# A change to a kernel

A Trainium2 kernel in raw Bass. Each change is traced through the code before it is run; then its result is given, and at the end why.

## The inputs

The reference program's inputs, by name, type and shape:

~~~text
L0_attn_x: float32 [16, 512, 128]
L0_attn_Wq: float32 [128, 128]
L0_attn_bq: float32 [128]
L0_attn_Wk: float32 [128, 128]
L0_attn_bk: float32 [128]
L0_attn_Wv: float32 [128, 128]
L0_attn_bv: float32 [128]
L0_attn_Wo: float32 [128, 128]
L0_attn_norm_w: float32 [8]
L0_ffn_in_proj_w: float32 [384, 128]
L0_ffn_in_proj_b: float32 [384]
L0_ffn_out_proj_w: float32 [128, 128]
L0_ffn_out_proj_b: float32 [128]
L0_ffn_ln1_g: float32 [128]
L0_ffn_ln1_b: float32 [128]
L0_ffn_ln2_g: float32 [128]
L0_ffn_ln2_b: float32 [128]
L0_ffn_wg: float32 [128, 8]
L0_ffn_w1: float32 [8, 128, 512]
L0_ffn_b1: float32 [8, 512]
L0_ffn_w2: float32 [8, 512, 128]
L0_ffn_b2: float32 [8, 128]
~~~

## The kernel

This version passes the check below. Parts that the changes do not touch are left out, as marked.

~~~python
from contextlib import ExitStack
import numpy as np
import concourse.bass as bass
from concourse import mybir
ALU = mybir.AluOpType
ACT = mybir.ActivationFunctionType
F32 = mybir.dt.float32
BF16 = mybir.dt.bfloat16
AX = mybir.AxisListType.X
P = 128
D = 128
LB, NS = 16, 512
TT = 4
NB = LB * NS // (TT * P)
# ... lines 15 to 20 left out
E, FF = 8, 512
# ... lines 22 to 25 left out
class Batch:
    def __init__(self, i, off):
        self.i, self.off = i, off
    def next(self, n=1):
        return Batch(self.i, self.off + n)
    def prev(self):
        return Batch(self.i, self.off - 1)
    @property
    def number(self):
        return self.i * 2 + self.off
    @property
    def parity(self):
        return self.off % 2
class Signal:
    def __init__(self, sem, per):
        self.sem, self.per = sem, per
    def by(self, b, n=None):
        const = b.off * self.per + (self.per if n is None else n) + 1
# ... lines 44 to 121 left out
        squared = squared_attention_and_experts(nc, t, bank, everything)
        program(nc, lasting.enter_context(nc.Block()), prep, soft, squared)
def program(nc, block, prep, soft, squared):
    Turn, TURNS, AHEAD, LAST = squared.Turn, squared.TURNS, squared.AHEAD, squared.LAST
    two = range(2)
    b0 = Batch(0, 0)
    IN_LOOP = (NB - 4) // 2
    after_loop = [Batch(0, o) for o in range(2 * IN_LOOP + 1, NB + 1)]
    LASTB = NB // 2 - 1
    def T(name):
        return Turn(b0, AHEAD, name)
    @block.sync
    def _(sp):
        soft.load(Batch(0, 0))
        soft.load(Batch(0, 1))
        start(sp, [*soft.signals, *squared.signals])
        for o in range(2, 6):
            soft.load(Batch(0, o))
        with sp.Fori(0, NB // 2 - 3) as i:
            for o in two:
                soft.load(Batch(i, o + 6))
                soft.store(Batch(i, o))
        for o in two:
            squared.load_x(Batch(0, o))
        for o in range(NB - 6, NB):
            soft.store(Batch(0, o))
        squared.turn_strips(b0)
        soft.all_stored()
        for o in two:
# ... lines 151 to 158 stand in the diff
        for o in two:
            squared.store(Batch(LASTB, o))
        squared.all_stored()
    @block.tensor
    def _(pe):
        prep.first_in(pe)
        soft.zeros_in(pe)
        prep.pe_column()
        soft.pe_step(Batch(0, -3))
        soft.pe_step(Batch(0, -2))
        soft.pe_step(Batch(0, -1))
        prep.rest_in(pe)
        prep.pe_experts()
        soft.pe_step(b0)
        with pe.Fori(0, IN_LOOP) as i:
            for o in (1, 2):
                soft.pe_step(Batch(i, o))
        s13, s14, s15, s16 = after_loop
        soft.pe_step(s13)
        soft.k_bank_free(pe)
        squared.pe_xT(b0, T("xT'"))
        soft.pe_step(s14)
        soft.v_s_banks_free(pe)
        for c in range(TT):
            squared.pe_qkv(b0, c, T(f"qkv'{c}"))
        soft.pe_step(s15)
        soft.pe_step(s16)
        prep.tables_in(pe)
        squared.pe_turn_qk(b0, 0, T("q'"))
        squared.pe_turn_qk(b0, 1, T("k'"))
        squared.pe_y1T(b0, T("y1T'"))
        squared.pe_logits(b0, T("lg'"))
        squared.pe_rank(b0, T("rank'"))
# ... lines 192 to 200 stand in the diff
        prep.act_loads()
        act.preload_act_table_set("natural_log_exp_and_others")
        prep.first_in(act)
        soft.zeros_in(act)
        for o in range(-3, 1):
            soft.act_step(Batch(0, o))
        with act.Fori(0, IN_LOOP) as i:
            for o in (1, 2):
                soft.act_step(Batch(i, o))
        squared.zeros_in(act)
        s13, s14, s15, s16 = after_loop
        soft.act_step(s13)
        squared.act_xT(b0, T("xT'"))
        soft.act_step(s14)
        squared.act_square_qk(b0)
        soft.act_step(s15)
        squared.act_rsqrt(b0)
        soft.act_step(s16)
        squared.act_double(b0)
        squared.act_qT(b0, T("q'"))
        squared.act_kg(b0, T("k'"))
        squared.act_vm(b0)
        squared.act_y1T(b0, T("y1T'"))
# ... lines 224 to 232 stand in the diff
        zero = pool.to_reg(0.0)
        prep.pool_fill()
        soft.pool_zero()
        soft.zeros_in(pool)
        soft.pool_step(Batch(0, -3))
        soft.pool_step(Batch(0, -2))
        squared.pool_zero()
        soft.pool_step(Batch(0, -1))
        prep.rest_in(pool)
        soft.pool_step(b0)
        with pool.Fori(0, IN_LOOP) as i:
            for o in (1, 2):
                soft.pool_step(Batch(i, o))
        s13, s14, s15, s16 = after_loop
        squared.pool_rstd(b0)
        soft.pool_step(s13)
        soft.pool_step(s14)
        soft.pool_step(s15)
        squared.pool_newton(b0)
# ... lines 252 to 264 stand in the diff
    def _(dve):
        prep.dve_zero()
        soft.zeros_in(dve)
        prep.first_in(dve)
        soft.dve_step(Batch(0, -3))
        prep.dve_column()
        soft.dve_step(Batch(0, -2))
        soft.dve_step(Batch(0, -1))
        prep.rest_in(dve)
        prep.dve_tables()
        prep.dve_experts()
        soft.dve_step(b0)
        with dve.Fori(0, IN_LOOP) as i:
            for o in (1, 2):
                soft.dve_step(Batch(i, o))
        s13, s14, s15, s16 = after_loop
        squared.dve_stats(b0)
        soft.dve_step(s13)
        squared.dve_xn(b0)
        soft.dve_step(s14)
        for c in range(TT):
            squared.dve_qkv(b0, c, T(f"qkv'{c}"))
        soft.dve_step(s15)
        squared.dve_ms(b0)
        prep.tables_in(dve)
        squared.dve_qn(b0)
        squared.dve_swap(b0)
        soft.dve_step(s16)
        squared.dve_rope(b0)
        squared.dve_qm(b0)
        squared.dve_zero_scores()
        squared.dve_gate(b0, T("lg'"))
# ... lines 297 to 312 stand in the diff
    opT, mexp, cpad, rope, nw, b2m, trig, b1T = (m[k] for k in ("opT", "mexp", "cpad", "rope", "nw", "b2m", "trig", "b1T"))
    pe, act, pool, dve = nc.tensor, nc.scalar, nc.gpsimd, nc.vector
    FC = FF // P
    sb, sem = m["sb"], m["sem"]
    w1T = sb("w1T", [P, E, FC, D])
    w2 = sb("w2", [P, E, FC, D])
    b1pad = sb("b1pad", [P, E, FC, TT * E])
    c32 = sb("c32", [TT * E, D])
    B_PB, B_C, B_M = bank[5], bank[5], bank[6:8]
    first_loaded, rest_loaded, experts_loaded = sem("first_loaded"), sem("rest_loaded"), sem("experts_loaded")
    b1pad_zeroed, rope_ready, b1pad_ready, pb_full, pb_ready = (
        sem(n) for n in ("b1pad_zeroed", "rope_ready", "b1pad_ready", "pb_full", "pb_ready"))
    m_full, m_read, c_full, c_ready, cpad_ready = (
        sem(n) for n in ("m_full", "m_read", "c_full", "c_ready", "cpad_ready"))
    early, *rest = m["loads"]
    rest += [(m["upper"][:], t["c_upper"]), (b2m[:], t["b2m"])]
    def act_loads():
        act.dma_start(*early).then_inc(first_loaded, 16)
        for to, src in rest:
            act.dma_start(to, src).then_inc(rest_loaded, 16)
        for e in range(0, E, 2):
            act.dma_start(w1T[:, e:e + 2], t["w1T"][:, e:e + 2]).then_inc(experts_loaded, 16)
            act.dma_start(w2[:, e:e + 2], t["w2"][:, e:e + 2]).then_inc(experts_loaded, 16)
# ... lines 336 to 393 left out
    phase = Phase()
    phase.act_loads = act_loads
    phase.first_in = first_in
    phase.rest_in = rest_in
    phase.pool_fill = pool_fill
    phase.pe_column = pe_column
    phase.dve_column = dve_column
    phase.pe_experts = pe_experts
    phase.dve_zero = dve_zero
    phase.dve_tables = dve_tables
    phase.dve_experts = dve_experts
    phase.tables_in = tables_in
    return phase
def softmax_attention(nc, t, bank, m):
# ... lines 408 to 422 left out
    xT = [sb(f"xT{i}", [P, TT * P]) for i in two]
# ... lines 424 to 448 left out
    s = {n: sig("a_" + n, per) for n, per in dict(
        stats=TT, mv=TT, veps=1, rstd=1, mr=1, nb=1, xn=TT, xT_full=1, xT=1, xb=1, q_full=1, q=1, k_full=1, k=HB, v_full=1, v=1,
# ... lines 451 to 467 left out
    def turn_x(b):
        pe.wait_ge(s["xn"].sem, s["xn"].by(b))
        pe.wait_ge(s["xT"].sem, s["xT"].by(b.prev()))
# ... lines 471 to 473 left out
    def project_qk(b):
        pe.wait_ge(s["xT"].sem, s["xT"].by(b))
        pe.wait_ge(s["q"].sem, s["q"].by(b.prev()))
        nc.tensor.matmul(B_Q[:], ipT[:, 0:D], xT[b.parity][:], start=True, stop=True).then_inc(s["q_full"].sem, 1)
        pe.wait_ge(s["k"].sem, s["k"].by(b.prev()))
        nc.tensor.matmul(B_K[:], ipT[:, D:2 * D], xT[b.parity][:], start=True, stop=True).then_inc(s["k_full"].sem, 1)
    def project_v(b):
        pe.wait_ge(s["v"].sem, s["v"].by(b.prev()))
        for c in range(TT):
            last = nc.tensor.matmul(B_V[:, c * D:(c + 1) * D], xT[b.parity][:, c * P:(c + 1) * P],
# ... lines 484 to 526 left out
    def copy_xT(b):
# ... lines 528 to 530 left out
        nc.scalar.activation(xT[b.parity][:], B_XT[:], ACT.Copy).then_inc(s["xT"].sem, 1)
    def copy_qk(b):
        act.wait_ge(s["q_full"].sem, s["q_full"].by(b))
        act.wait_ge(s["sc_full"].sem, s["sc_full"].by(b.prev()))
        nc.scalar.activation(qT[:], B_Q[:], ACT.Identity, bias=bcol[:, 0:1]).then_inc(s["q"].sem, 1)
        act.wait_ge(s["k_full"].sem, s["k_full"].by(b))
        for h in range(HB):
            r = slice(32 * h, 32 * h + 32)
            nc.scalar.activation(kTm[r, h, :], B_K[r, :], ACT.Identity, bias=bcol[r, 1:2]).then_inc(s["k"].sem, 1)
# ... lines 540 to 551 left out
    def norm(b):
        act.wait_ge(s["nb"].sem, s["nb"].by(b))
        act.wait_ge(s["xT_full"].sem, s["xT_full"].by(b.prev()))
        for c in range(TT):
            nc.scalar.activation(xn[:, c, :], xs[b.parity][:, c, :], ACT.Identity, bias=nb[:, c:c + 1],
                                 scale=rstd[:, c:c + 1]).then_inc(s["xn"].sem, 1)
    def norm1(b):
        act.wait_ge(s["nb1"].sem, s["nb1"].by(b))
        act.wait_ge(s["yg"].sem, s["yg"].by(b.prev()))
        for c in range(TT):
            nc.scalar.activation(yn[:, c, :], B_Y[b.parity][:, c * D:(c + 1) * D], ACT.Identity, bias=nb1[:, c:c + 1],
# ... lines 563 to 637 left out
    def copy_xb(b):
        dve.wait_ge(s["xT"].sem, s["xT"].by(b))
        dve.wait_ge(s["y_full"].sem, s["y_full"].by(b.next(-2)))
        nc.vector.tensor_scalar(xb[b.parity][:], xT[b.parity][:], pbcol[:], None, ALU.add).then_inc(s["xb"].sem, 1)
# ... lines 642 to 696 left out
    phase = Phase()
    phase.signals = [*s.values(), zeroed, *stored]
    phase.load = load
    phase.store = store
    phase.all_stored = all_stored
    phase.pe_step = pe_step
    phase.act_step = act_step
    phase.pool_step = pool_step
    phase.dve_step = dve_step
    phase.pool_zero = pool_zero
    phase.zeros_in = zeros_in
    phase.banks_free = banks_free
    phase.k_bank_free = k_bank_free
    phase.v_s_banks_free = v_s_banks_free
    phase.memory_free = memory_free
    return phase
def squared_attention_and_experts(nc, t, bank, m):
# ... lines 714 to 729 left out
    y1T = [sb(f"y1T{i}", [P, TT * P]) for i in two]
# ... lines 731 to 750 left out
    xT = sb("b_xT", [P, TT * P])
    qkv = [sb(f"qkv{i}", [P, TT, 3 * D]) for i in two]
    ms, lnv, r0, va, ra, rb, rc, rr = (sb(n, [P, TT, H2]) for n in ("ms", "lnv", "r0", "va", "ra", "rb", "rc", "rr"))
    zT = sb("zT", [P, TT * P])
    lg = sb("lg", [P, TT, E])
    top = sb("top", [P, TT])
    sh = sb("sh", [P, TT, E])
    ge = sb("ge", [P, TT, E])
    gs = sb("gs", [P, TT])
    gr = sb("gr", [P, TT])
    pick = sb("pick", [P, TT, E])
    best = sb("best", [P, TT])
    oh = sb("oh", [P, TT, E])
    ohb = sb("ohb", [P, TT, E], BF16)
    loc = sb("loc", [P, TT, E])
    keep = sb("keep", [P, TT, E])
    w = [sb(f"w{i}", [P, TT, E]) for i in two]
    wT = sb("wT", [TT * E, P])
    stats2, mv2, rstd2 = sb("stats2", [P, TT, 6]), sb("mv2", [P, TT, 2]), sb("rstd2", [P, TT])
    S_BANKS, G_BANKS, ST_A, ST_B, B_Z = bank[0:2], bank[2:5], bank[5], bank[6], bank[7]
    x_loaded = [sem(f"b_x_loaded{i}") for i in two]
    y_loaded = [sem(f"b_y_loaded{i}") for i in two]
    stored = [Signal(sem(f"b_stored{i}"), 0) for i in two]
    passed = sem("passed")
    zeroed = Signal(sem("b_zeroed"), 1)
    scores_zero = sem("scores_zero")
    alone = sem("b_alone")
    s = {n: Signal(sem("b_" + n), per) for n, per in dict(
        stats=TT, mv=TT, veps=1, rstd=1, xn=TT, xxn=1, res=1, xT=1, qkv=TT, qkv_used=1, vm=2 * TT, vrev=64, sq=1, ms=1, lnv=1, r0=1,
        va=1, ra=1, rb=1, rc=1, rr=1, qn=1, t1=TT, t2=2, qr=1, qd=2, qT=1, qm=GA, kg=GA, q_used=1,
        fk=TT - 1, fq=TT - 1, fqT=2 * (TT - 1), st_full=TT - 1, state=2 * (TT - 1),
# ... lines 782 to 789 stand in the diff
    MOVED = {"xT'": ("xT", 1, 1), "q'": ("qT", 1, 1), "k'": ("kg", GA, 1), "y1T'": ("y1T", 1, 1), "lg'": ("lg", 1, 1),
             "rank'": ("carry", 1, 1), "wT": ("wT", 1, 0), "bias": ("ym", 1, 0), "out": ("zo", 1, 0)}
    MOVED.update({f"qkv'{c}": ("qkv", c + 1, 1) for c in range(TT)})
    MOVED.update({f"fq{c}{h}": ("fqT", 2 * c - 1 + (h == "b"), 0) for c in range(1, TT) for h in "ab"})
    MOVED.update({f"y{c}{h}": ("acc", E * c + E // 2 * (1 + (h == "b")), 0) for c in range(TT) for h in "ab"})
    assert len(TURNS) % len(G_BANKS) == 0
    class Turn:
        def __init__(self, b, names, name):
            k = names.index(name)
            self.to = G_BANKS[k % len(G_BANKS)]
            if names is AHEAD:
                self.full = k + 1
            else:
                self.full = b.i * (2 * len(TURNS)) + b.off * len(TURNS) + len(AHEAD) + k + 1
            k -= len(G_BANKS)
            if names is AHEAD:
                before, of = (names[k], b.prev()) if k >= 0 else (TURNS[k], b.prev().prev())
            else:
                before, of = (names[k], b) if k >= 0 else (TURNS[k], b.prev())
            signal, n, ahead = MOVED[before]
            self.prior = s[signal]
            self.moved = self.prior.by(of.next() if ahead else of, n)
    xv = x.rearrange("b (c p) d -> b p c d", p=P)
    yv = y1_dram.rearrange("b (c p) d -> b p c d", p=P)
    ov = out.rearrange("b (c p) d -> b p c d", p=P)
    LASTB = NB // 2 - 1
    def turn_strips(b):
        sp.wait_ge(s["qkv"].sem, s["qkv"].by(b))
        for r in range(P // ST):
            a, z = ST * r, P - ST * (r + 1)
            sp.dma_start(vrev[z:z + ST, :, :], qkv[b.parity][a:a + ST, :, 2 * D + D // 2:3 * D]).then_inc(s["vrev"].sem, 16)
    def load_x(b):
        if not (isinstance(b.i, int) and b.number < 2):
            sp.wait_ge(s["res"].sem, s["res"].by(b.prev().prev()))
        sp.dma_start(xs[b.parity][:], xv[b.number]).then_inc(x_loaded[b.parity], 16)
# ... lines 825 to 834 left out
    def pe_xT(b, turn):
        pe.wait_ge(s["xn"].sem, s["xn"].by(b))
        pe.wait_ge(turn.prior.sem, turn.moved)
        to = turn.to
        for c in range(TT):
            last = nc.tensor.transpose(to[:, c * P:(c + 1) * P], xn[:, c, :], ident[:])
        last.then_inc(passed, 1)
    def pe_qkv(b, c, turn):
        pe.wait_ge(s["xT"].sem, s["xT"].by(b))
        pe.wait_ge(turn.prior.sem, turn.moved)
        to = turn.to
        nc.tensor.matmul(to[:, 0:3 * D], xT[:, c * P:(c + 1) * P], wqkvT[:], start=True, stop=True).then_inc(passed, 1)
    def pe_turn_qk(b, which, turn):
        pe.wait_ge(s["qr"].sem, s["qr"].by(b))
        pe.wait_ge(turn.prior.sem, turn.moved)
        to = turn.to
        for c in range(TT):
            last = nc.tensor.transpose(to[:, c * P:(c + 1) * P], qr[:, c, which * D:(which + 1) * D], ident[:])
        last.then_inc(passed, 1)
# ... lines 854 to 879 left out
    def pe_state(b, c):
# ... lines 881 to 885 left out
        for k in range(FB):
            to = ST_A[:, k * P:(k + 1) * P] if k < 4 else ST_B[:, 0:P]
            last = nc.tensor.matmul(to, fk[c % 2][:].rearrange("p h o i -> p (h o i)")[:, k * P:(k + 1) * P],
                                    qkv[b.parity][:, c, 2 * D:3 * D], start=(c == 0 and k in (0, 4)), stop=(c == TT - 2),
# ... lines 890 to 916 left out
    def pe_y1T(b, turn):
        pe.wait_ge(y_loaded[b.parity], b.i * 16 + 16 * (b.off // 2 + 1))
        pe.wait_ge(turn.prior.sem, turn.moved)
        to = turn.to
        for c in range(TT):
            last = nc.tensor.transpose(to[:, c * P:(c + 1) * P], y1[b.parity][:, c, :], ident[:])
        last.then_inc(passed, 1)
    def pe_logits(b, turn):
        pe.wait_ge(s["y1T"].sem, s["y1T"].by(b))
        pe.wait_ge(turn.prior.sem, turn.moved)
        to = turn.to
        for c in range(TT):
            last = nc.tensor.matmul(to[:, c * E:(c + 1) * E], y1T[b.parity][:, c * P:(c + 1) * P], wg[:], start=True, stop=True)
# ... lines 930 to 939 left out
            last = nc.tensor.matmul(to[:, TT * E:(TT + 1) * E], ones[:], o2[:, c * E:(c + 1) * E], start=False, stop=(c == TT - 1),
                                    skip_group_check=True)
        last.then_inc(passed, 1)
    def pe_wT(b, turn):
        pe.wait_ge(s["w"].sem, s["w"].by(b))
        pe.wait_ge(turn.prior.sem, turn.moved)
        to = turn.to
        nc.tensor.transpose(to[0:TT * E, 0:P], w[b.parity][:].rearrange("p c e -> p (c e)"), ident[:]).then_inc(passed, 1)
    def pe_expert(b, c, half, turn):
        pe.wait_ge(turn.prior.sem, turn.moved)
        to = turn.to
        nc.tensor.matmul(to[:], y1T[b.parity][:, c * P:(c + 1) * P], mexp[:, half * 512:(half + 1) * 512], start=True, stop=True)\
            .then_inc(passed, 1)
    def pe_bias(b, turn):
        pe.wait_ge(s["wT"].sem, s["wT"].by(b))
        pe.wait_ge(turn.prior.sem, turn.moved)
        to = turn.to
        for c in range(TT):
            last = nc.tensor.matmul(to[:, c * D:(c + 1) * D], wT[:], cpad[:, c, :], start=True, stop=True)
        last.then_inc(passed, 1)
    def pe_body(b, names):
        def T(name):
            return Turn(b, names, name)
# ... lines 963 to 996 stand in the diff
        pe_values(b, 2)
        pe_expert(b, 2, 1, T("y2b"))
# ... lines 999 to 1011 stand in the diff
        act.wait_ge(passed, turn.full)
        src = turn.to
        act.wait_ge(s["qkv"].sem, s["qkv"].by(b.prev()))
        nc.scalar.activation(xT[:], src[:], ACT.Copy).then_inc(s["xT"].sem, 1)
    def act_vm(b):
        act.wait_ge(s["qkv"].sem, s["qkv"].by(b))
        act.wait_ge(s["vrev"].sem, s["vrev"].by(b))
        for c in range(TT):
            for rev in two:
                to = bass.AP(vm[b.parity], (c * HA + rev * HA // 2) * 32, [[TT * HA * 32, P], [GA * 32, GA // 2], [32 + DA, GA], [1, DA]])
                src = vrev[:, c, :] if rev else qkv[b.parity][:, c, 2 * D:2 * D + D // 2]
                nc.scalar.activation(to, src.rearrange("p (g j d) -> p g j d", g=GA // 2, j=GA), ACT.Copy).then_inc(s["vm"].sem, 1)
    def act_square_qk(b):
        act.wait_ge(s["qkv"].sem, s["qkv"].by(b))
        act.wait_ge(s["ms"].sem, s["ms"].by(b.prev()))
        nc.scalar.activation(sq[:].rearrange("p c h d -> p c (h d)"), qkv[b.parity][:, :, 0:2 * D], ACT.Square).then_inc(s["sq"].sem, 1)
    def act_rsqrt(b):
        act.wait_ge(s["ms"].sem, s["ms"].by(b))
        act.wait_ge(s["rr"].sem, s["rr"].by(b.prev()))
        nc.scalar.activation(lnv[:], ms[:], ACT.Ln, bias=eps[:], scale=1.0 / DA).then_inc(s["lnv"].sem, 1)
        act.wait_ge(s["lnv"].sem, s["lnv"].by(b))
        nc.scalar.activation(r0[:], lnv[:], ACT.Exp, scale=-0.5).then_inc(s["r0"].sem, 1)
    def act_double(b):
# ... lines 1035 to 1061 left out
        for k, turn in enumerate(turns):
# ... lines 1063 to 1068 left out
            wide = 4 if k == 0 else FB - 4
            nc.scalar.activation(fqT[(c + 1) % 2][:, 4 * k:4 * k + wide, :].rearrange("p k q -> p (k q)"), src[:, 0:wide * P],
                                 ACT.Copy).then_inc(s["fqT"].sem, 1)
    def act_zT(b, c):
        act.wait_ge(s["z_full"].sem, s["z_full"].by(b, c + 1))
        act.wait_ge(s["zo"].sem, s["zo"].by(b.prev()))
        nc.scalar.activation(zT[:, c * P:(c + 1) * P], B_Z[:, 0:P], ACT.Copy).then_inc(s["z"].sem, 1)
    def act_y1T(b, turn):
        act.wait_ge(passed, turn.full)
        src = turn.to
        act.wait_ge(s["acc"].sem, s["acc"].by(b.prev().prev()))
        nc.scalar.activation(y1T[b.parity][:], src[:], ACT.Copy).then_inc(s["y1T"].sem, 1)
    def act_gate(b):
        act.wait_ge(s["sh"].sem, s["sh"].by(b))
        act.wait_ge(s["gs"].sem, s["gs"].by(b.prev()))
        nc.scalar.activation(ge[:], sh[:], ACT.Exp).then_inc(s["ge"].sem, 1)
    def act_wT(b, turn):
        act.wait_ge(passed, turn.full)
        src = turn.to
        act.wait_ge(s["ym"].sem, s["ym"].by(b.prev()))
        nc.scalar.activation(wT[:], src[0:TT * E, 0:P], ACT.Copy).then_inc(s["wT"].sem, 1)
    def act_body(b, names):
        def T(name):
            return Turn(b, names, name)
# ... lines 1093 to 1111 stand in the diff
        if more:
            act_rsqrt(n)
            act_gate(n)
        act_square(b, 3, 0)
        if more:
            act_vm(n)
        act_zT(b, 2)
# ... lines 1119 to 1128 stand in the diff
            pool.sem_inc(alone, 1)
            half, rev = n // 2, n % 2
            g = half + 2 * rev
            heads = pat[c % 2][:, g * GA:(g + 1) * GA, :]
            if rev:
                last = nc.gpsimd.tensor_tensor(heads, heads, revmask[:].unsqueeze(1).broadcast_to([P, GA, P]), ALU.mult)
            else:
                last = nc.gpsimd.affine_select(out=heads, in_=heads, compare_op=ALU.is_ge, fill=zero, base=0,
                                               pattern=[[0, GA], [1, P]], channel_multiplier=-1)
            last.then_inc(s["masked"].sem, 1)
    def pool_rstd(b):
        pool.wait_ge(s["mv"].sem, s["mv"].by(b))
        pool.wait_ge(s["xn"].sem, s["xn"].by(b.prev()))
        nc.gpsimd.tensor_tensor(rstd[:], mv[:, :, 1], lneps[:], ALU.add).then_inc(s["veps"].sem, 1)
        pool.wait_ge(s["veps"].sem, s["veps"].by(b))
        nc.gpsimd.tensor_tensor(rstd[:], rstd[:], mhalf[:], ALU.pow).then_inc(s["rstd"].sem, 1)
    def pool_newton(b):
        pool.wait_ge(s["ms"].sem, s["ms"].by(b))
        pool.sem_inc(alone, 1)
        nc.gpsimd.tensor_scalar(va[:], ms[:], 1.0 / DA, RMS_EPS, ALU.mult, ALU.add).then_inc(s["va"].sem, 1)
        pool.wait_ge(s["r0"].sem, s["r0"].by(b))
        nc.gpsimd.tensor_tensor(ra[:], r0[:], r0[:], ALU.mult).then_inc(s["ra"].sem, 1)
        pool.wait_ge(s["va"].sem, s["va"].by(b))
        pool.wait_ge(s["ra"].sem, s["ra"].by(b))
        nc.gpsimd.tensor_tensor(rb[:], ra[:], va[:], ALU.mult).then_inc(s["rb"].sem, 1)
        pool.wait_ge(s["rb"].sem, s["rb"].by(b))
        pool.sem_inc(alone, 1)
        nc.gpsimd.tensor_scalar(rc[:], rb[:], -0.5, 1.5, ALU.mult, ALU.add).then_inc(s["rc"].sem, 1)
        pool.wait_ge(s["rc"].sem, s["rc"].by(b))
        pool.wait_ge(s["qn"].sem, s["qn"].by(b.prev()))
        nc.gpsimd.tensor_tensor(rr[:], rc[:], r0[:], ALU.mult).then_inc(s["rr"].sem, 1)
    def pool_cos(b):
        pool.wait_ge(s["qn"].sem, s["qn"].by(b))
        pool.wait_ge(s["qr"].sem, s["qr"].by(b.prev()))
        for c in range(TT):
            nc.gpsimd.tensor_tensor(t1[:, c], qn[:, c], rope[:, 0, c, :].unsqueeze(1).broadcast_to([P, H2, DA]), ALU.mult).then_inc(s["t1"].sem, 1)
    def pool_rstd2(b):
        pool.wait_ge(s["mv2"].sem, s["mv2"].by(b))
        pool.wait_ge(s["z2"].sem, s["z2"].by(b.prev()))
        nc.gpsimd.tensor_tensor(rstd2[:], mv2[:, :, 1], lneps[:], ALU.add).then_inc(s["veps2"].sem, 1)
        pool.wait_ge(s["veps2"].sem, s["veps2"].by(b))
        nc.gpsimd.tensor_tensor(rstd2[:], rstd2[:], mhalf[:], ALU.pow).then_inc(s["rstd2"].sem, 1)
    def pool_gain(b):
# ... lines 1172 to 1183 stand in the diff
        pool_mask(b, 1, zero)
# ... lines 1185 to 1190 stand in the diff
        for i in two:
            nc.gpsimd.memset(vm[i][:], 0.0)
            last = nc.gpsimd.memset(kg[i][:], 0.0)
        last.then_inc(zeroed.sem, 1)
    def zeros_in(eng):
        eng.wait_ge(zeroed.sem, zeroed.by(Batch(0, 0)))
    def dve_zero_scores():
        for i in two:
            nc.vector.memset(S_BANKS[i][:], 0.0).then_inc(scores_zero, 1)
    def scores_zeroed(eng):
        eng.wait_ge(scores_zero, 2)
    def dve_stats(b):
        dve.wait_ge(x_loaded[b.parity], b.i * 16 + 16 * (b.off // 2 + 1))
        dve.wait_ge(s["veps"].sem, s["veps"].by(b.prev()))
        for c in range(TT):
            nc.vector.bn_stats(stats[:, c, :], xs[b.parity][:, c, :]).then_inc(s["stats"].sem, 1)
        dve.wait_ge(s["stats"].sem, s["stats"].by(b))
        dve.sem_inc(alone, 1)
        for c in range(TT):
            nc.vector.bn_aggr(mv[:, c, :], stats[:, c, :]).then_inc(s["mv"].sem, 1)
    def dve_xn(b):
        dve.wait_ge(s["rstd"].sem, s["rstd"].by(b))
        dve.wait_ge(s["xT"].sem, s["xT"].by(b.prev()))
        dve.wait_ge(s["xxn"].sem, s["xxn"].by(b.prev()))
        for c in range(TT):
            nc.vector.tensor_scalar(xn[:, c, :], xs[b.parity][:, c, :], mv[:, c, 0:1], rstd[:, c:c + 1],
                                    ALU.subtract, ALU.mult).then_inc(s["xn"].sem, 1)
# ... lines 1218 to 1224 left out
    def dve_qkv(b, c, turn):
        dve.wait_ge(passed, turn.full)
        src = turn.to
        if c == 0:
            dve.wait_ge(s["z_full"].sem, s["z_full"].by(b.prev().prev()))
            dve.wait_ge(s["qr"].sem, s["qr"].by(b.prev().prev()))
        nc.vector.tensor_tensor(qkv[b.parity][:, c, :], src[:, 0:3 * D], bqkv[:], ALU.add).then_inc(s["qkv"].sem, 1)
# ... lines 1232 to 1235 left out
    def dve_qn(b):
        dve.wait_ge(s["rr"].sem, s["rr"].by(b))
        dve.wait_ge(s["qr"].sem, s["qr"].by(b.prev()))
        nc.vector.tensor_tensor(qn[:], qkv[b.parity][:, :, 0:2 * D].rearrange("p c (h d) -> p c h d", d=DA),
# ... lines 1240 to 1252 left out
    def dve_qm(b):
        dve.wait_ge(s["qT"].sem, s["qT"].by(b))
        dve.wait_ge(s["pat"].sem, s["pat"].by(b.prev().prev()))
        for j in range(GA):
            nc.vector.tensor_scalar(qm[b.parity][:, j, :], qT[:], jmask[:, j:j + 1], None, ALU.mult).then_inc(s["qm"].sem, 1)
# ... lines 1258 to 1264 left out
    def dve_fk(b, c):
        dve.wait_ge(s["qd"].sem, s["qd"].by(b))
        if c == 2:
            dve.wait_ge(s["st_full"].sem, s["st_full"].by(b, 1))
        else:
            dve.wait_ge(s["st_full"].sem, s["st_full"].by(b.prev()))
        features(fk[c % 2], b, c, 1).then_inc(s["fk"].sem, 1)
    def dve_fq(b, c):
        dve.wait_ge(s["qd"].sem, s["qd"].by(b))
        if c == 3:
            dve.wait_ge(s["fqT"].sem, s["fqT"].by(b, 2))
        else:
            dve.wait_ge(s["fqT"].sem, s["fqT"].by(b.prev()))
        features(fq[(c + 1) % 2], b, c, 0).then_inc(s["fq"].sem, 1)
    def dve_state(b, c):
        dve.wait_ge(s["st_full"].sem, s["st_full"].by(b, c + 1))
        if c == 2:
            dve.wait_ge(s["z_full"].sem, s["z_full"].by(b, 2))
        else:
            dve.wait_ge(s["z_full"].sem, s["z_full"].by(b.prev()))
        nc.vector.tensor_tensor(state[c % 2][:, 0:4, :], ST_A[:].rearrange("p (k d) -> p k d", k=4), featw[:, 0:4, :], ALU.mult)\
            .then_inc(s["state"].sem, 1)
        nc.vector.tensor_tensor(state[c % 2][:, 4, :], ST_B[:, 0:P], featw[:, 4, :], ALU.mult).then_inc(s["state"].sem, 1)
    def dve_gate(b, turn):
# ... lines 1289 to 1291 left out
        nc.vector.tensor_copy(lg[:].rearrange("p c e -> p (c e)"), src[:, 0:TT * E]).then_inc(s["lg"].sem, 1)
        dve.wait_ge(s["lg"].sem, s["lg"].by(b))
        nc.vector.tensor_reduce(top[:], lg[:], AX, ALU.max).then_inc(s["top"].sem, 1)
        dve.wait_ge(s["top"].sem, s["top"].by(b))
        dve.wait_ge(s["ge"].sem, s["ge"].by(b.prev()))
        nc.vector.tensor_tensor(sh[:], lg[:], top[:].unsqueeze(2).broadcast_to([P, TT, E]), ALU.subtract).then_inc(s["sh"].sem, 1)
# ... lines 1298 to 1310 left out
        nc.vector.reciprocal(gr[:], gs[:]).then_inc(s["gr"].sem, 1)
    def dve_rank(b, turn):
        dve.wait_ge(passed, turn.full)
        src = turn.to
        nc.vector.tensor_tensor(loc[:], src[:, 0:TT * E].rearrange("p (c e) -> p c e", c=TT),
                                carry[:].unsqueeze(1).broadcast_to([P, TT, E]), ALU.add).then_inc(s["loc"].sem, 1)
        dve.wait_ge(s["loc"].sem, s["loc"].by(b))
        nc.vector.tensor_tensor(carry[:], src[:, TT * E:(TT + 1) * E], carry[:], ALU.add).then_inc(s["carry"].sem, 1)
        nc.vector.scalar_tensor_tensor(out=keep[:], in0=loc[:], scalar=float(CAP), in1=oh[:], op0=ALU.is_lt, op1=ALU.mult).then_inc(s["keep"].sem, 1)
        dve.wait_ge(s["keep"].sem, s["keep"].by(b))
        dve.wait_ge(s["gr"].sem, s["gr"].by(b))
        dve.wait_ge(s["acc"].sem, s["acc"].by(b.prev().prev()))
        nc.vector.tensor_tensor(w[b.parity][:], keep[:], gr[:].unsqueeze(2).broadcast_to([P, TT, E]), ALU.mult).then_inc(s["w"].sem, 1)
    def dve_expert(b, c, half, turn):
        dve.wait_ge(passed, turn.full)
        src = turn.to
        dve.wait_ge(s["w"].sem, s["w"].by(b))
        for k in range(E // 2):
            e = half * (E // 2) + k
            if e:
                dve.wait_ge(s["acc"].sem, s["acc"].by(b, c * E + e))
            else:
                dve.wait_ge(s["z2"].sem, s["z2"].by(b.prev()))
# ... lines 1334 to 1344 stand in the diff
        dve.wait_ge(s["stats2"].sem, s["stats2"].by(b))
        dve.sem_inc(alone, 1)
        for c in range(TT):
            nc.vector.bn_aggr(mv2[:, c, :], stats2[:, c, :]).then_inc(s["mv2"].sem, 1)
    def dve_norm2(b):
        dve.wait_ge(s["rstd2"].sem, s["rstd2"].by(b))
        dve.wait_ge(s["zg"].sem, s["zg"].by(b.prev()))
        for c in range(TT):
            nc.vector.tensor_scalar(z[:, c, :], acc[0][:, c, :], mv2[:, c, 0:1], rstd2[:, c:c + 1], ALU.subtract, ALU.mult).then_inc(s["z2"].sem, 1)
    def dve_residual(b, turn):
        dve.wait_ge(passed, turn.full)
        dve.wait_ge(s["outs"].sem, s["outs"].by(b.prev()))
        nc.vector.tensor_tensor(zo[:], turn.to[:].rearrange("p (c d) -> p c d", c=TT), res[b.parity][:], ALU.add).then_inc(s["zo"].sem, 1)
    def dve_out(b):
        dve.wait_ge(s["zg"].sem, s["zg"].by(b))
        dve.wait_ge(s["zo"].sem, s["zo"].by(b))
        done = b.i * 16 + 16 * (b.off // 2)
# ... lines 1362 to 1402 stand in the diff
            dve_swap(n)
        dve_expert(b, 2, 0, T("y2a"))
        if more:
            dve_gate_sum(n)
        dve_expert(b, 2, 1, T("y2b"))
# ... lines 1408 to 1417 stand in the diff
    phase.load_x = load_x
    phase.turn_strips = turn_strips
    phase.dve_zero_scores = dve_zero_scores
    phase.scores_zeroed = scores_zeroed
    phase.load_y1 = load_y1
    phase.store = store
    phase.all_stored = all_stored
    phase.pe_xT = pe_xT
    phase.pe_qkv = pe_qkv
    phase.pe_turn_qk = pe_turn_qk
    phase.pe_y1T = pe_y1T
    phase.pe_logits = pe_logits
    phase.pe_rank = pe_rank
    phase.pe_body = pe_body
    phase.act_xT = act_xT
    phase.act_vm = act_vm
    phase.act_square_qk = act_square_qk
    phase.act_rsqrt = act_rsqrt
    phase.act_double = act_double
    phase.act_qT = act_qT
    phase.act_kg = act_kg
    phase.act_y1T = act_y1T
    phase.act_gate = act_gate
    phase.act_body = act_body
    phase.pool_rstd = pool_rstd
    phase.pool_newton = pool_newton
    phase.pool_cos = pool_cos
    phase.pool_rstd2 = pool_rstd2
    phase.pool_gain = pool_gain
    phase.pool_body = pool_body
    phase.pool_zero = pool_zero
    phase.zeros_in = zeros_in
    phase.dve_stats = dve_stats
    phase.dve_xn = dve_xn
    phase.dve_res = dve_res
    phase.dve_qkv = dve_qkv
    phase.dve_ms = dve_ms
    phase.dve_qn = dve_qn
    phase.dve_swap = dve_swap
    phase.dve_rope = dve_rope
    phase.dve_qm = dve_qm
# ... lines 1459 to 1465 stand in the diff
    phase.dve_fq = dve_fq
    phase.dve_body = dve_body
    phase.Turn = Turn
    phase.TURNS = TURNS
    phase.AHEAD = AHEAD
    phase.LAST = LAST
    return phase
def constants():
    pos = np.arange(NS, dtype=np.float32)
    inv = np.float32(1.0) / np.float32(10000.0) ** (np.arange(0, DA, 2, dtype=np.float32) / np.float32(DA))
    ang = np.outer(pos, inv.astype(np.float32)).astype(np.float32)
    ang = np.concatenate([ang, ang], -1)
    cos, sin = np.cos(ang), np.sin(ang)
    sin[:, 0::2] *= -1
    trig = np.stack([cos, sin]).reshape(2, TT, P, DA).transpose(2, 0, 1, 3)
    row, col = np.arange(P)[:, None], np.arange(P)[None, :]
    f = np.arange(FB * P)
    weight = np.array([1, 2, 2, 2, 1], np.float32)[(f // DA) % OFF] / DA ** 2
    featw = (f[:, None] // (OFF * DA) == col // DA) * weight[:, None]
    return {
        "ident": np.eye(P, dtype=np.float32),
        "trig": np.ascontiguousarray(trig, dtype=np.float32),
        "featw": np.ascontiguousarray(featw.reshape(FB, P, P).transpose(1, 0, 2), dtype=np.float32),
# ... lines 1489 to 1533 left out
~~~

## The check

Each version is built for the chip and then run in the instruction-level simulator with its race detector on. The run must end, and the outputs must be finite and agree with the reference within bounds. A version can fail by a data race, a semaphore race, a deadlock, NaN or inf, wrong values, a read of memory that it has not written, or a refusal by the build. The simulator fills memory that was never written with NaN and refuses most reads of bytes that still belong to an earlier tile.

## Change 1, to the kernel above

~~~diff
--- before.py
+++ after.py
@@ -151,8 +151,8 @@
             squared.load_y1(Batch(0, o))
         with sp.Fori(0, LASTB) as i:
             for o in two:
+                squared.load_x(Batch(i, o + 2))
                 squared.turn_strips(Batch(i, o + 1))
-                squared.load_x(Batch(i, o + 2))
                 squared.load_y1(Batch(i, o + 2))
                 squared.store(Batch(i, o))
         squared.turn_strips(Batch(LASTB, 1))
@@ -192,9 +192,11 @@
         soft.banks_free(pe)
         squared.scores_zeroed(pe)
         squared.pe_body(b0, TURNS)
-        with pe.Fori(0, LASTB) as i:
+        with pe.Fori(0, LASTB - 1) as i:
             for o in (1, 2):
                 squared.pe_body(Batch(i, o), TURNS)
+        squared.pe_body(Batch(LASTB, -1), TURNS)
+        squared.pe_body(Batch(LASTB, 0), TURNS)
         squared.pe_body(Batch(LASTB, 1), LAST)
     @block.scalar
     def _(act):
@@ -224,9 +226,11 @@
         squared.act_gate(b0)
         soft.memory_free(act)
         squared.act_body(b0, TURNS)
-        with act.Fori(0, LASTB) as i:
+        with act.Fori(0, LASTB - 1) as i:
             for o in (1, 2):
                 squared.act_body(Batch(i, o), TURNS)
+        squared.act_body(Batch(LASTB, -1), TURNS)
+        squared.act_body(Batch(LASTB, 0), TURNS)
         squared.act_body(Batch(LASTB, 1), LAST)
     @block.gpsimd
     def _(pool):
@@ -252,13 +256,16 @@
         prep.tables_in(pool)
         squared.pool_cos(b0)
         soft.pool_step(s16)
+        squared.pool_rstd(Batch(0, 1))
         soft.memory_free(pool)
         squared.pool_body(b0, zero, before=False)
-        with pool.Fori(0, LASTB) as i:
+        with pool.Fori(0, LASTB - 1) as i:
             for o in (1, 2):
                 squared.pool_body(Batch(i, o), zero)
+        squared.pool_body(Batch(LASTB, -1), zero)
+        squared.pool_body(Batch(LASTB, 0), zero, more=1)
         last_b = Batch(LASTB, 1)
-        squared.pool_body(last_b, zero, more=False)
+        squared.pool_body(last_b, zero, more=0)
         squared.pool_rstd2(last_b)
         squared.pool_gain(last_b)
     @block.vector
@@ -297,16 +304,21 @@
         squared.dve_gate_sum(b0)
         squared.dve_rank(b0, T("rank'"))
         squared.dve_res(b0)
+        squared.dve_stats(Batch(0, 1))
+        squared.dve_xn(Batch(0, 1))
         soft.memory_free(dve)
         squared.dve_fq(b0, 1)
         squared.dve_body(b0, TURNS, before=False)
-        with dve.Fori(0, LASTB) as i:
+        with dve.Fori(0, LASTB - 1) as i:
             for o in (1, 2):
                 squared.dve_body(Batch(i, o), TURNS)
+        squared.dve_body(Batch(LASTB, -1), TURNS)
+        squared.dve_body(Batch(LASTB, 0), TURNS, more=1)
         last_b = Batch(LASTB, 1)
-        squared.dve_body(last_b, LAST)
-        squared.dve_ln2(last_b, Turn(last_b, LAST, "bias"))
+        squared.dve_body(last_b, LAST, more=0)
+        squared.dve_ym(last_b, Turn(last_b, LAST, "bias"))
         squared.dve_residual(last_b, Turn(last_b, LAST, "out"))
+        squared.dve_stats2(last_b)
         squared.dve_norm2(last_b)
         squared.dve_out(last_b)
 def preparation(nc, t, bank, m):
@@ -782,8 +794,8 @@
         s_full=HA, pat=HA, masked=HA, z_full=TT, z=TT, y1T=1, lg=1, top=1, sh=1, ge=1, gs=1, gr=1,
         pick=1, best=1, oh=1, ohb=1, loc=1, keep=1, w=1, carry=1, wT=1, acc=TT * E, ym=1,
         stats2=TT, mv2=TT, veps2=1, rstd2=1, z2=TT, zg=1, zo=1, outs=1).items()}
-    TURNS = ["wT", "fq1a", "fq1b", "xT'", "y0a", "y0b", "qkv'0", "qkv'1", "y1T'", "fq2a", "fq2b", "y1a", "qkv'2", "qkv'3", "lg'",
-             "fq3a", "fq3b", "y1b", "y2a", "y2b", "rank'", "y3a", "q'", "y3b", "k'", "bias", "out"]
+    TURNS = ["wT", "xT'", "fq1a", "fq1b", "y0a", "qkv'0", "qkv'1", "y0b", "fq2a", "fq2b", "qkv'2", "y1a", "qkv'3", "y1T'", "y1b",
+             "lg'", "fq3a", "fq3b", "y2a", "y2b", "rank'", "q'", "y3a", "k'", "y3b", "bias", "out"]
     AHEAD = ["xT'", "qkv'0", "qkv'1", "qkv'2", "qkv'3", "q'", "k'", "y1T'", "lg'", "rank'"]
     assert sorted(AHEAD) == sorted(n for n in TURNS if "'" in n)
     LAST = [n for n in TURNS if "'" not in n]
@@ -963,34 +975,34 @@
         n, more = b.next(), names is TURNS
         pe_scores(b, 0, 0)
         pe_wT(b, T("wT"))
+        if more:
+            pe_xT(n, T("xT'"))
         pe_fq(b, 1, (T("fq1a"), T("fq1b")))
         pe_scores(b, 0, 1)
         pe_state(b, 0)
-        if more:
-            pe_xT(n, T("xT'"))
         pe_scores(b, 1, 0)
         pe_expert(b, 0, 0, T("y0a"))
         pe_values(b, 0)
+        if more:
+            pe_qkv(n, 0, T("qkv'0"))
+            pe_qkv(n, 1, T("qkv'1"))
         pe_expert(b, 0, 1, T("y0b"))
         pe_scores(b, 1, 1)
-        if more:
-            pe_qkv(n, 0, T("qkv'0"))
-            pe_qkv(n, 1, T("qkv'1"))
-            pe_y1T(n, T("y1T'"))
         pe_fq(b, 2, (T("fq2a"), T("fq2b")))
         pe_state(b, 1)
+        if more:
+            pe_qkv(n, 2, T("qkv'2"))
         pe_scores(b, 2, 0)
         pe_expert(b, 1, 0, T("y1a"))
-        if more:
-            pe_qkv(n, 2, T("qkv'2"))
         pe_values(b, 1)
         if more:
             pe_qkv(n, 3, T("qkv'3"))
+            pe_y1T(n, T("y1T'"))
         pe_scores(b, 2, 1)
+        pe_expert(b, 1, 1, T("y1b"))
         if more:
             pe_logits(n, T("lg'"))
         pe_fq(b, 3, (T("fq3a"), T("fq3b")))
-        pe_expert(b, 1, 1, T("y1b"))
         pe_state(b, 2)
         pe_scores(b, 3, 0)
         pe_expert(b, 2, 0, T("y2a"))
@@ -999,13 +1011,12 @@
         pe_scores(b, 3, 1)
         if more:
             pe_rank(n, T("rank'"))
+            pe_turn_qk(n, 0, T("q'"))
         pe_expert(b, 3, 0, T("y3a"))
+        if more:
+            pe_turn_qk(n, 1, T("k'"))
         pe_values(b, 3)
-        if more:
-            pe_turn_qk(n, 0, T("q'"))
         pe_expert(b, 3, 1, T("y3b"))
-        if more:
-            pe_turn_qk(n, 1, T("k'"))
         pe_bias(b, T("bias"))
         pe_out(b, T("out"))
     def act_xT(b, turn):
@@ -1093,19 +1104,18 @@
         n, more = b.next(), names is TURNS
         act_square(b, 0, 0)
         act_wT(b, T("wT"))
+        if more:
+            act_xT(n, T("xT'"))
         act_fqT(b, 1, (T("fq1a"), T("fq1b")))
         act_square(b, 0, 1)
-        if more:
-            act_xT(n, T("xT'"))
         act_square(b, 1, 0)
         act_zT(b, 0)
         act_square(b, 1, 1)
-        if more:
-            act_y1T(n, T("y1T'"))
         act_fqT(b, 2, (T("fq2a"), T("fq2b")))
         act_square(b, 2, 0)
         act_zT(b, 1)
         if more:
+            act_y1T(n, T("y1T'"))
             act_square_qk(n)
         act_square(b, 2, 1)
         act_fqT(b, 3, (T("fq3a"), T("fq3b")))
@@ -1119,10 +1129,9 @@
         act_square(b, 3, 1)
         if more:
             act_double(n)
-        act_zT(b, 3)
-        if more:
             act_qT(n, T("q'"))
             act_kg(n, T("k'"))
+        act_zT(b, 3)
     def pool_mask(b, c, zero):
         for n in range(GA):
             pool.wait_ge(s["pat"].sem, s["pat"].by(b, GA * c + n + 1))
@@ -1172,12 +1181,10 @@
         pool.wait_ge(s["z2"].sem, s["z2"].by(b))
         pool.wait_ge(s["outs"].sem, s["outs"].by(b.prev()))
         nc.gpsimd.tensor_tensor(zg[:], z[:], ln[:, 2, :].unsqueeze(1).broadcast_to([P, TT, D]), ALU.mult).then_inc(s["zg"].sem, 1)
-    def pool_body(b, zero, more=True, before=True):
+    def pool_body(b, zero, more=2, before=True):
         n, p = b.next(), b.prev()
         if before:
             pool_rstd2(p)
-        if more:
-            pool_rstd(n)
         pool_mask(b, 0, zero)
         if before:
             pool_gain(p)
@@ -1185,6 +1192,9 @@
         pool_mask(b, 2, zero)
         if more:
             pool_newton(n)
+        if more == 2:
+            pool_rstd(n.next())
+        if more:
             pool_cos(n)
         pool_mask(b, 3, zero)
     def pool_zero():
@@ -1334,11 +1344,12 @@
             prior = y1[b.parity][:, c, :] if e == 0 else acc[(e + 1) % 2][:, c, :]
             nc.vector.scalar_tensor_tensor(out=acc[e % 2][:, c, :], in0=src[:, k * D:(k + 1) * D], scalar=w[b.parity][:, c, e:e + 1], in1=prior,
                                            op0=ALU.mult, op1=ALU.add).then_inc(s["acc"].sem, 1)
-    def dve_ln2(b, turn):
+    def dve_ym(b, turn):
         dve.wait_ge(passed, turn.full)
         src = turn.to
         dve.wait_ge(s["acc"].sem, s["acc"].by(b))
         nc.vector.tensor_tensor(acc[0][:], acc[1][:], src[:].rearrange("p (c d) -> p c d", c=TT), ALU.add).then_inc(s["ym"].sem, 1)
+    def dve_stats2(b):
         dve.wait_ge(s["ym"].sem, s["ym"].by(b))
         for c in range(TT):
             nc.vector.bn_stats(stats2[:, c, :], acc[0][:, c, :]).then_inc(s["stats2"].sem, 1)
@@ -1362,41 +1373,42 @@
         if not isinstance(b.i, int) or done > 0:
             dve.wait_ge(stored[b.parity].sem, done + 1)
         nc.vector.tensor_tensor(outs[b.parity][:], zg[:], zo[:], ALU.add).then_inc(s["outs"].sem, 1)
-    def dve_body(b, names, before=True):
+    def dve_body(b, names, before=True, more=2):
         def T(name):
             return Turn(b, names, name)
-        n, p, more = b.next(), b.prev(), names is TURNS
+        n, p = b.next(), b.prev()
         if before:
-            dve_ln2(p, Turn(p, TURNS, "bias"))
+            dve_ym(p, Turn(p, TURNS, "bias"))
             dve_residual(p, Turn(p, TURNS, "out"))
+            dve_stats2(p)
         dve_fk(b, 0)
-        if more:
-            dve_stats(n)
-            dve_xn(n)
+        dve_fk(b, 1)
         if before:
             dve_norm2(p)
         dve_state(b, 0)
-        dve_fk(b, 1)
         dve_expert(b, 0, 0, T("y0a"))
         dve_fq(b, 2)
         if before:
             dve_out(p)
-        dve_expert(b, 0, 1, T("y0b"))
         if more:
             dve_qkv(n, 0, T("qkv'0"))
             dve_qkv(n, 1, T("qkv'1"))
+        dve_expert(b, 0, 1, T("y0b"))
+        dve_state(b, 1)
+        dve_fk(b, 2)
+        if more:
+            dve_qkv(n, 2, T("qkv'2"))
+        dve_expert(b, 1, 0, T("y1a"))
+        dve_fq(b, 3)
+        if more:
+            dve_qkv(n, 3, T("qkv'3"))
             dve_res(n)
-        dve_state(b, 1)
-        dve_expert(b, 1, 0, T("y1a"))
-        if more:
-            dve_qkv(n, 2, T("qkv'2"))
-            dve_qkv(n, 3, T("qkv'3"))
-        dve_fk(b, 2)
-        dve_fq(b, 3)
-        if more:
             dve_ms(n)
+        if more == 2:
+            dve_stats(n.next())
+        dve_expert(b, 1, 1, T("y1b"))
+        if more:
             dve_gate(n, T("lg'"))
-        dve_expert(b, 1, 1, T("y1b"))
         dve_state(b, 2)
         if more:
             dve_qn(n)
@@ -1408,10 +1420,13 @@
         if more:
             dve_rope(n)
             dve_rank(n, T("rank'"))
+        if more == 2:
+            dve_xn(n.next())
         dve_expert(b, 3, 0, T("y3a"))
+        if more:
+            dve_qm(n)
         dve_expert(b, 3, 1, T("y3b"))
         if more:
-            dve_qm(n)
             dve_fq(n, 1)
     phase = Phase()
     phase.signals = [*s.values(), zeroed, *stored]
@@ -1459,7 +1474,8 @@
     phase.dve_gate = dve_gate
     phase.dve_gate_sum = dve_gate_sum
     phase.dve_rank = dve_rank
-    phase.dve_ln2 = dve_ln2
+    phase.dve_ym = dve_ym
+    phase.dve_stats2 = dve_stats2
     phase.dve_residual = dve_residual
     phase.dve_norm2 = dve_norm2
     phase.dve_out = dve_out
~~~

### Trace

1. The diff, hunk by hunk.
 - SP loop: `load_x(o + 2)` moves above `turn_strips(o + 1)` (`xs`, `vrev`).
 - PE and ACT programs: the loop shrinks to `LASTB - 1` trips, with bodies `Batch(LASTB, -1)` and `Batch(LASTB, 0)` peeled off.
 - Pool program: `pool_rstd(Batch(0, 1))` is added before the loop; the tail bodies carry `more` 2, 1, 0.
 - DVE program: `dve_stats` and `dve_xn` of batch 1 are added before `memory_free`; the tail is peeled likewise and `dve_ln2` is split.
 - `TURNS`: a new order over the three `G_BANKS`.
 - `pe_body`: new places for xT', qkv', y1T', y1b, q', k'.
 - `act_body`: `act_xT` and `act_y1T` move; `act_zT(b, 3)` goes last.
 - `pool_body`: `pool_rstd(n.next())` follows `pool_newton(n)`.
 - `dve_ym`/`dve_stats2`: one function becomes two.
 - `dve_body`: stats and xn now serve b+2; fk1, qkv, res, gate and qm move.
 - The export list follows the split.

2. SP order. `load_x(b+2)` waits for `res.by(b)`, which DVE gives in body b-1. The preceding SP instruction, `store(b-1)`, needs `outs(b-1)`, from `dve_out(p)` in body b. `dve_stats(b+2)` comes after that `dve_out(p)`, so SP reaches the load before DVE blocks on it. `turn_strips(b+1)` waits for `qkv(b+1)`. Had it stayed first, the load would also have waited for qkv(b+1), which DVE also issues before the stats. Neither form closes a cycle.

3. Is `vrev` overwritten before `act_vm(b)` has read it? `turn_strips(b+1)` waits for qkv(b+1), which needs `xT(b+1)` from ACT. `act_xT(n)` still stands after the previous body's `act_vm` on ACT, and the Trainium skill ("PSUM") calls that queue strict FIFO. The order through xT survives.

4. Peeling. NB = 8192/512 = 16 and LASTB = 7. Body b0 is batch 0; i = 0..5 with offsets 1, 2 gives 1..12; then 7*2-1 = 13, 14, 15. All are covered once. Parity of offset -1 is 1, correct for 13. `Turn.full` for 13 has base 7*54 - 27 + 10 = 361 = 13*27 + 10. For 15 under LAST the base is 378 + 27 + 10 = 415 = 15*27 + 10. `dve_out(p)` in body 13 has p = Batch(7, -2): done = 112 - 16 = 96, and batch 12 follows six parity-0 stores, 96.

5. x_loaded. Body Batch(i, 1) calls stats on offset 3: 16i + 32; batch 2i+3 is parity-1 load number i+2. Offset 4 gives 16i + 48 for parity-0 load i+3. Batch 13 calls stats on Batch(7, 1): 112 + 16 = 128, the eighth load. Batch 14 has `more=1` and skips stats, rstd and xn of a batch 16. All three engines stop at batch 15 together.

6. PE order against TURNS: wT, xT', fq1a, fq1b, y0a, qkv'0, qkv'1, y0b, fq2a, fq2b, qkv'2, y1a, qkv'3, y1T', y1b, lg', fq3a, fq3b, y2a, y2b, rank', q', y3a, k', y3b, bias, out. `pe_body` issues exactly these. There are 27, divisible by 3. LAST, the unprimed 17, matches the branch without `more`.

7. First body's banks. AHEAD leaves y1T' (k=7) in G1, lg' (8) in G2, rank' (9) in G0. The formula's priors for batch 0, turns 0 to 2, belong to batch -1 and are already met: `ym` gives -1+1+1 = 1. Does xT' in G1 overwrite y1T' before ACT reads it? `pe_logits(b0)` already waited for `y1T.by(b0)` on PE. G0 is guarded by `w(b0)`, which DVE makes after its rank reads. For G2, PE's own rank turn consumes values derived from lg; its wait is unprinted, but fq1a's place there also follows `w(b0)`.

8. Preamble. `dve_stats(Batch(0, 1))` waits for x_loaded[1] >= 16, loaded earlier by SP, and `veps(b0)`. `dve_xn` waits for `rstd(1)`; Pool reaches it after `pool_cos(b0)` and s16. DVE passed its own s16 beforehand, so Pool is not blocked on later DVE work. `stats`, `mv`, `rstd` and `xn` were already used by batch 0 before memory_free, and `xs[1]` was already loaded there. xn(0) is protected by `xT(0)` and `xxn(0)`.

9. Early statistics. Could `mv` be overwritten while xn still needs it? `dve_stats(b+2)` in body b follows `dve_xn(b+1)` of body b-1 on DVE, whose completion DVE has learnt by then through the `passed` wait of `dve_qkv(n)`, and waits for `veps(b+1)`. `rstd` is rewritten only after `xn(b+1)`. `dve_xn(b+2)` waits for xT(b+1) and xxn(b+1); `dve_res(n)` precedes it in the body. Dve_res's interior is left out, but mv, rstd and xn for n are intact when it runs.

10. Deadlock, first half of body b. PE xT' needs `xn(n)` from body b-1 and `ym(p)`, now DVE's first act. fq1a needs `zo(p)`, second. y0a needs ACT's xT(n), placed before fqT1. DVE's norm2 needs rstd2(p), which Pool gives first. `dve_state(b, 0)` follows PE's state 0, whose fk0 is ready. qkv'0 and qkv'1 need fqT1 and values 0 needs Pool mask 0; neither needs DVE's qkv. y0b needs y0a; fq2a and fq2b need qkv'0 and qkv'1. fk2 waits only `st_full(b, 1)`.

11. Middle. qkv'2 needs y0b; y1a needs fq2a; qkv'3 needs fq2b; y1T' needs qkv'2. ACT does zT1, y1T, square_qk, so DVE's `dve_ms(n)` gets sq. y1b needs y1a, lg' needs qkv'3, fq3a needs y1T', fq3b needs y1b. DVE consumes y1b right after stats(b+2), satisfied by step 2. ACT then passes fqT3, rsqrt and gate, the last needing `sh` from DVE's gate after y1b.

12. End. Pool newton gets r0, then rstd(b+2) from mv already written, then cos after DVE's qn. PE rank' needs fq3b; q' needs y2a and qr(n); y3a needs y2b; k' needs rank'; y3b needs q'. DVE: rope, rank, xn(b+2), y3a, qm, y3b. ACT reaches qT after square(3,1) and double, not needing values 3. kg comes before zT3, and PE issues k' before values 3, so ACT is not stuck. out needs kg and z, both then available.

13. Moved writes. fk1 is written early under `st_full(b.prev())`, covering PE's read of fk[1]. Expert y0a overwrites acc[0] after `z2(b.prev())`. `dve_residual` between ym and stats2 writes zo only. No operand type changes and no buffer is added.

14. Forecast. No fault is found. The riskiest new access is `dve_xn` for b+2 overwriting the single `xn`; it is closed by `xT.by(b.prev())` and `xxn.by(b.prev())`. The residual risk is in unprinted waits of scores, values and dve_res. A pass is expected.

Verdict before the run: it passes the check (chance of passing: 86 in 100).

### Result

The version passed the check.

## Why change 1 passed

A near version deadlocked:

~~~text
DeadlockException: Deadlock detected!
simulate(): machine quiescent with 5 timeline(s) still parked — deadlock:
  Core 0: PL waits for DVE, DVE waits for ACT, ACT waits for PL.
  The program has branches, so an instruction said to be still to come may never run.
  Core 0: PL is stuck at I-4238 (EventSemaphore, just before kernel.py:1151): b_mv (Sem167) is 5 and must be >= 9. DVE I-5272 (BNStatsAggregate, kernel.py:1220) would add 1, but comes 32 instructions after I-5223, where DVE is stuck; 19 more instructions would add to it.
[cut]
~~~

From that version to this one:

~~~diff
--- before.py
+++ after.py
@@ -256,6 +256,6 @@
         prep.tables_in(pool)
         squared.pool_cos(b0)
+        soft.pool_step(s16)
         squared.pool_rstd(Batch(0, 1))
-        soft.pool_step(s16)
         soft.memory_free(pool)
         squared.pool_body(b0, zero, before=False)
~~~

The most fragile place is the Pool preamble. `squared.pool_rstd(Batch(0, 1))` opens with a wait for `mv` of batch 1: 1 * 4 + 4 + 1 = 9. The adds come from `squared.dve_stats(Batch(0, 1))`, which DVE issues only after `soft.dve_step(s16)`, `dve_rope`, `dve_qm`, the gate, the rank and `dve_res`. Pool waits in program order, so whatever DVE and ACT still need from Pool before those statistics must already have been issued. The line that ensures this is `soft.pool_step(s16)`, placed before `pool_rstd`.

The near version swaps just these two lines. Its message shows Pool at `b_mv` 5, needing 9. The 5 is the start value 1 plus batch 0's four adds. DVE I-5272, which would add to it, comes 32 instructions after I-5223, where DVE waits for ACT, and ACT waits for Pool. The withheld step s16 is likely what ACT lacks; its interior is left out and the message does not name that wait. With s16 first, ACT and DVE get past their own s16, and DVE reaches the statistics.

The rule comes from the code and the message: a wait placed early on an in-order engine must not hold back work that its own producer needs before it can meet that wait. Inside the bodies `pool_rstd(n.next())` follows `pool_newton(n)`, and `dve_stats(n.next())` is issued before `y1b`; it needs `veps(n)` from Pool's previous body and the load of x, for which SP first waits on `outs(p)` and `res(b)`.

On a chip. No chip run of this version is shown, and a pass in the simulator leaves that open.

The trace in hindsight. The forecast was right. Step 8 touched the deciding place and named s16 before `pool_rstd`, but its reason is false: "DVE passed its own s16 beforehand, so Pool is not blocked on later DVE work". Pool is blocked there until DVE has passed rope, qm, gate, rank and res and brought `mv` to 9. No printed line makes DVE finish s16 first; what matters is that Pool has issued its own.

Step 10 is false in "fk2 waits only `st_full(b, 1)`": `dve_fk` also waits for `qd.by(b)`.

The bank and count arithmetic of steps 4 to 7, 11 and 12 recounts correctly. Steps 7 and 9 leaned on left-out waits in the rank turn and `dve_res`; the pass settles those for the simulator.

To carry over. When a stage is hoisted one batch ahead into a preamble, list everything its engine issues after the new wait and check that the producer of the awaited semaphore needs none of it before it makes the awaited adds, directly or through a third engine.
